# A change to a kernel

A Trainium2 kernel in raw Bass. Each change is traced through the code before it is run; then its result is given, and at the end why.

## The inputs

The reference program's inputs, by name, type and shape:

~~~text
x: float32 [6250, 256]
src: int32 [106250]
dst: int32 [106250]
edge_attr_2: float32 [106250, 2]
L0_gnn_W_forward: float32 [64, 256]
L0_gnn_W_reverse: float32 [64, 256]
L0_gnn_attn_forward: float32 [1, 4, 64]
L0_ffn_W_gat: float32 [256, 16]
L0_ffn_att_src: float32 [4, 4]
L0_ffn_att_dst: float32 [4, 4]
L0_ffn_b_gat: float32 [16]
L0_ffn_ln_gamma: float32 [16]
L0_ffn_ln_beta: float32 [16]
L0_ffn_W1: float32 [4, 256, 512]
L0_ffn_b1: float32 [4, 512]
L0_ffn_W2: float32 [4, 512, 256]
L0_ffn_b2: float32 [4, 256]
L0_ffn_edge_index: int32 [2, 131072]
L1_gnn_W: float32 [256, 256]
L1_gnn_b: float32 [256]
L1_gnn_bn_w: float32 [256]
L1_gnn_bn_b: float32 [256]
L1_ffn_router_w1: float32 [256, 128]
L1_ffn_router_b1: float32 [128]
L1_ffn_router_w2: float32 [128, 6]
L1_ffn_router_b2: float32 [6]
L1_ffn_expert_w1: float32 [6, 256, 256]
L1_ffn_expert_b1: float32 [6, 256]
L1_ffn_expert_w2: float32 [6, 256, 256]
L1_ffn_expert_b2: float32 [6, 256]
L1_ffn_expert_w3: float32 [6, 256, 256]
L1_ffn_expert_b3: float32 [6, 256]
~~~

## The kernel

This version passes the check below. Parts that the changes do not touch are left out, as marked.

~~~python
import collections
import concourse.bass as bass
from concourse import mybir
from contextlib import ExitStack
F32 = mybir.dt.float32
I32 = mybir.dt.int32
F32R = mybir.dt.float32r
ALU = mybir.AluOpType
ACT = mybir.ActivationFunctionType
AX = mybir.AxisListType
RED = bass.bass_isa.ReduceOp
P = 128
N = 6250
D = 256
KD = D // P
# ... lines 16 to 18 left out
T = 8
GE = P * T
# ... lines 21 to 23 left out
G2 = E2 // GE
H = 4
# ... lines 26 to 28 left out
W = 2 * P
EX0 = 4
HB = NB // 2
SC = EX0 * H + H
F0 = 512
M0 = F0 // P
# ... lines 35 to 39 left out
    def __init__(self, eng, sem, base=0):
        self.eng, self.sem, self.base, self.n = eng, sem, base, 0
# ... lines 42 to 47 left out
def at(i, k=1):
    return bass.ds(i * k, k)
class Mem:
    order = {}
    def __init__(self, nc, stack, prefix):
        self.nc, self.stack, self.prefix = nc, stack, prefix
# ... lines 54 to 60 left out
    def sb(self, name, shape, dt=F32):
        return self.stack.enter_context(self.nc.sbuf_tensor(f"{self.prefix}_{name}", shape, dt))
    def ps(self, name, shape):
        return self.stack.enter_context(self.nc.psum_tensor(f"{self.prefix}_{name}", shape, F32))
    def sem(self, name):
        self.nums.append(self.waiting.popleft())
        self.sems.append(self.nc.alloc_semaphore(f"{self.prefix}_{name}", self.nums[-1]))
        return self.sems[-1]
def layernorm_stats(nc, prefix, X, rstd, nmr, loads=()):
    with ExitStack() as stack:
# ... lines 71 to 79 left out
        block = stack.enter_context(nc.Block())
        @block.sync
        def _(sp):
            for to, of in loads:
                sp.dma_start(to, of).then_inc(loaded, 16)
# ... lines 85 to 87 left out
        def _(dve):
            EACH = 10
            with dve.Fori(0, NB // EACH) as i:
                for k in range(EACH):
                    n = i * EACH + k
                    last = nc.vector.bn_stats(st[:, at(n), :], X[:, at(n), :])
                last.then_inc(stats_in, 1)
# ... lines 95 to 108 left out
            nc.scalar.activation(t1[:, :], t0[:, :], ACT.Sqrt).then_inc(std_ready, 1)
def normalize_project(nc, prefix, X, rstd, nmr, ident, wproj, out, tcol, table, t_hT, plus=None):
# ... lines 111 to 129 stand in the diff
            with eng.Fori(1, NB // Q) as i:
                for k in range(Q):
                    body(i * Q + k, k)
            for n in range(NB - NB % Q, NB):
                body(n, n % Q)
# ... lines 135 to 158 stand in the diff
            blocks(pe, turn)
            product(NB - 1, (NB - 1) % Q)
        @block.vector
        def _(dve):
            def take(n, k):
# ... lines 164 to 179 stand in the diff
            take(NB - 1, (NB - 1) % Q)
        @block.sync
        def _(sp):
            def rows(n, k):
                sp.wait_ge(out_ready, n + 1)
                sp.dma_start(table[bass.ds((n - 1) * P, W), :].rearrange("(b p) c -> p b c", p=P),
                             out[:, bass.ds(n - 1, 2), 0:tcol]).then_inc(stored, 16)
            def store(n, k):
                if k % 2 == 0:
                    return
                if t_hT is not None:
                    sp.wait_ge(hT_ready, n + 1)
                    pair = n // 2 if isinstance(n, int) else (n - k) // 2 + k // 2
                    sp.dma_start(t_hT[at(pair), :, :].rearrange("a p (k c) -> (a p) k c", k=KD),
                                 hT[k // 2][:, :, :]).then_inc(hT_stored[k // 2], 16)
                rows(n, k)
# ... lines 196 to 203 stand in the diff
        cmp = m.sb("cmp", [P, NB, ex, ex])
        eq = m.sb("eq", [P, NB, ex, ex])
# ... lines 206 to 211 left out
        block = stack.enter_context(nc.Block())
        wide = [P, NB, ex, ex]
        @block.vector
        def _(dve):
# ... lines 216 to 219 left out
            nc.vector.tensor_tensor(d[:, :, :], S[:, :, :], top[:, :].unsqueeze(2).to_broadcast([P, NB, ex]),
                                    ALU.subtract).then_inc(d_ready, 1)
# ... lines 222 to 237 left out
def wait(eng, sem, n):
    if not (isinstance(n, int) and n <= 0):
        eng.wait_ge(sem, n)
# ... lines 241 to 257 left out
        self.first = m.sb("first", [P, G1])
# ... lines 259 to 261 left out
        self.iota = m.sb("iota", [P, W])
# ... lines 263 to 266 left out
        dst = m.sb("dst", [P, G1 * T], I32)
        first = m.sb("first", [P, G1], I32)
# ... lines 269 to 284 left out
        block = stack.enter_context(nc.Block())
# ... lines 286 to 332 left out
def sorted_graph(nc, prefix, table, row, gr, C, ACC, weigh, flag=None):
# ... lines 334 to 336 left out
        rows = [m.sb(f"rows{s}", [P, T, row]) for s in range(2)]
        hot = [m.sb(f"hot{s}", [P, T, P]) for s in range(2)]
# ... lines 339 to 352 left out
        landed = [m.sem(f"landed{s}") for s in range(2)]
# ... lines 354 to 356 left out
        scores_ready = m.sem("scores_ready")
# ... lines 358 to 363 left out
        block = stack.enter_context(nc.Block())
# ... lines 365 to 388 left out
            def group(n, s):
                link = Steps(dve, step, n * STEPS)
                def mark_places():
                    wait(dve, summed, n - 1)
                    nc.vector.tensor_tensor(hot[s][:, :, :], gr.iota[:, 0:P].unsqueeze(1).to_broadcast([P, T, P]),
                                            gr.rel[:, at(n, T)].unsqueeze(2).to_broadcast([P, T, P]),
                                            ALU.is_equal).then_inc(hot_ready, 1)
                if not weigh:
                    mark_places()
                dve.wait_ge(landed[s], (n - s) * (8 * T) + 16 * T)
                put(n + 2, s)
                if weigh:
                    nc.vector.tensor_tensor(prod[:, :, :, :],
                                            rows[s][:, :, :].rearrange("p t (a c) -> p t a c", a=2),
                                            weigh.attr[:, at(n, T), :].unsqueeze(3).to_broadcast([P, T, 2, MC]),
                                            ALU.mult).then_inc(rows_used, 1)
                    mark_places()
                    dve.wait_ge(rows_used, n + 1)
                    wait(dve, val_ready, n)
                    link(nc.vector.tensor_tensor(msg[:, :, :], prod[:, :, 0, :], prod[:, :, 1, :], ALU.add))
                    nsc = msg[:, :, OF:MC]
                    link.mark(nc.vector.tensor_tensor(weigh.smax[:, :, :], weigh.smax[:, :, :], nsc, ALU.max))
                    link(nc.vector.scalar_tensor_tensor(sco[:, :, :], nsc, 0.2, nsc, ALU.mult, ALU.max))
                    assert link.n == STEPS
                    nc.vector.tensor_tensor(sco[:, :, :], sco[:, :, :],
                                            weigh.shift[:, :].unsqueeze(1).to_broadcast([P, T, H]),
                                            ALU.subtract).then_inc(scores_ready, 1)
                    dve.wait_ge(weights_ready, n + 1)
                    for hd in range(H):
                        last = nc.vector.tensor_tensor(
                            val[s][:, :, hd * OF:(hd + 1) * OF], msg[:, :, 0:OF],
                            val[s][:, :, H * OF + hd:H * OF + hd + 1].to_broadcast([P, T, OF]), ALU.mult)
                    last.then_inc(val_ready, 1)
                wait(dve, moved, n - 1)
                nc.vector.tensor_scalar(move[s][:, :], gr.diff[:, :], gr.off[:, at(n)], None,
                                        ALU.is_equal).then_inc(move_ready, 1)
                if not (isinstance(n, int) and n < 2):
                    add_sums(n - 2, s)
# ... lines 427 to 439 left out
            def group(n, s):
                if weigh:
                    act.wait_ge(scores_ready, n + 1)
                    wait(act, summed, n - 1)
                    nc.scalar.activation(val[s][:, :, H * OF:C], sco[:, :, :], ACT.Exp).then_inc(weights_ready, 1)
                if not (isinstance(n, int) and n < 1):
                    take_window(n - 1, 1 - s)
# ... lines 447 to 460 left out
            def group(n, s):
                pe.wait_ge(hot_ready, n + 1)
                if weigh:
                    pe.wait_ge(val_ready, n + 1)
                else:
                    pe.wait_ge(landed[s], (n - s) * (8 * T) + 16 * T)
                wait(pe, wsum_ready, n - 1)
                for t in range(T):
                    last = nc.tensor.matmul(psW[s][:, 0:C], hot[s][:, t, :], val[s][:, t, :],
                                            start=(t == 0), stop=(t == T - 1))
                last.then_inc(summed, 1)
                if not (isinstance(n, int) and n < 1):
                    onto_blocks(n - 1, 1 - s)
# ... lines 474 to 481 left out
        rows = m.sb("rows", [P, T, row])
        hot = m.sb("hot", [P, T, W])
# ... lines 484 to 497 left out
        landed = m.sem("landed")
        scores_ready = m.sem("scores_ready")
# ... lines 500 to 503 left out
        block = stack.enter_context(nc.Block())
# ... lines 505 to 593 left out
        block = stack.enter_context(nc.Block())
# ... lines 595 to 626 left out
        block = stack.enter_context(nc.Block())
# ... lines 628 to 649 left out
        block = stack.enter_context(nc.Block())
# ... lines 651 to 660 left out
        block = stack.enter_context(nc.Block())
# ... lines 662 to 677 left out
def source_range(nc, prefix, keep, best, wide_range):
    with ExitStack() as stack:
        m = Mem(nc, stack, prefix)
        V = EX0 * H
# ... lines 682 to 689 left out
        block = stack.enter_context(nc.Block())
# ... lines 691 to 711 left out
def segment_max(nc, prefix, keep, best, table_src, t_edge, src_in, dst_in, flag):
    with ExitStack() as stack:
        m = Mem(nc, stack, prefix)
        V = EX0 * H
        src = m.sb("src", [P, (G2 + 2) * T], I32)
        dst = m.sb("dst", [P, (G2 + 2) * T], I32)
# ... lines 718 to 720 left out
        rows = m.sb("rows", [P, T, V + H])
# ... lines 722 to 730 left out
        landed = m.sem("landed")
# ... lines 732 to 735 left out
        block = stack.enter_context(nc.Block())
# ... lines 737 to 741 left out
        def _(sp):
            def body():
                sp.dma_start(src[:, :], src_in).then_inc(loaded, 16)
                sp.dma_start(dst[:, :], dst_in).then_inc(loaded, 16)
# ... lines 746 to 754 left out
        def _(pool):
            def body():
                nc.gpsimd.iota(pidi[:, :], pattern=[[0, 1]], base=0, channel_multiplier=1).then_inc(pid_done, 1)
                with pool.Fori(0, G2) as g:
                    pool.wait_ge(staged, g + 1)
                    pool.sem_inc(pool_turn, 1)
                    for t in range(T):
# ... lines 762 to 764 left out
                        ).then_inc(landed, 16)
            when(pool, flag, body)
        @block.vector
        def _(dve):
            def body():
# ... lines 770 to 775 left out
                with dve.Fori(0, G2) as g:
# ... lines 777 to 779 left out
                    dve.wait_ge(landed, g * (16 * T) + 16 * T)
# ... lines 781 to 785 left out
                    with dve.Fori(0, NB) as b:
# ... lines 787 to 794 left out
                        link(nc.vector.tensor_reduce(top[:, 0, :], cand[:, :, :].rearrange("p e h -> p h e"), AX.X,
                                                     ALU.max))
# ... lines 797 to 803 stand in the diff
        t0 = m.sb("t0", [P, NB, H])
        t1 = m.sb("t1", [P, NB, H])
        rows = m.sb("rows", [P, NB, 2 * H])
        step = m.sem("step")
        rows_ready = m.sem("rows_ready")
# ... lines 809 to 815 stand in the diff
            link = Steps(dve, step)
            link(nc.vector.tensor_tensor(t1[:, :, :], keep[:, :, V:V + H], keep[:, :, V + H:], ALU.add))
            link(nc.vector.tensor_tensor(t0[:, :, :], keep[:, :, V + H:], best[:, :, :], ALU.add))
            nc.vector.tensor_copy(rows[:, :, 0:H], keep[:, :, V + H:]).then_inc(rows_ready, 1)
# ... lines 820 to 825 stand in the diff
            link(nc.vector.tensor_tensor(A[:, :, 0:V].rearrange("p n (h e) -> p n h e", e=EX0),
                                         keep[:, :, 0:V].rearrange("p n (h e) -> p n h e", e=EX0),
# ... lines 828 to 833 stand in the diff
        def _(sp):
# ... lines 835 to 854 stand in the diff
        val = m.sb("val", [P, T, SC])
        part = [m.sb(f"part{k}", [P, T, SC], F32R) for k in range(2)]
        wide = [[m.sb(f"wide{s}{k}", [P, TH, HB, SC], F32R) for k in range(2)] for s in range(2)]
        zero = m.sb("zero", [P, HB * SC], F32R)
        hT = m.sb("hT", [P, KD, W])
# ... lines 860 to 867 stand in the diff
        gathering = m.sem("gathering")
        landed = [m.sem(f"landed{s}") for s in range(2)]
        rows_used = m.sem("rows_used")
        scores_ready = m.sem("scores_ready")
        weights_ready = m.sem("weights_ready")
        val_ready = m.sem("val_ready")
        high_ready = m.sem("high_ready")
        wide_ready = m.sem("wide_ready")
# ... lines 876 to 881 stand in the diff
        hid_ready = m.sem("hid_ready")
        y_made = m.sem("y_made")
        y_ready = m.sem("y_ready")
        y_stored = [m.sem(f"y_stored{s}") for s in range(2)]
        block = stack.enter_context(nc.Block())
# ... lines 887 to 904 stand in the diff
            sp.dma_start(dst[:, :], dst_in).then_inc(loaded, 16)
            with sp.Fori(0, HB) as i:
                for e in range(EX0):
                    sp.wait_ge(y_ready, i * EX0 + (e + 1))
                    sp.dma_start(t_y[at(i), :, e, :].rearrange("a p c -> (a p) c"),
                                 y[e % 2][:, :, :].rearrange("p q d -> p (q d)")).then_inc(y_stored[e % 2], 16)
            for s in range(2):
                sp.wait_ge(y_stored[s], 16 * (UNITS // 2))
        @block.gpsimd
        def _(pool):
            def gather(n, s):
                pool.wait_ge(staged, n * 2 + 2)
                wait(pool, rows_used, n - 1)
# ... lines 918 to 923 stand in the diff
                        ).then_inc(landed[s], 16)
            pairs(pool, G2, gather)
        @block.vector
        def _(dve):
# ... lines 928 to 961 stand in the diff
                                        val[:, :, V:].unsqueeze(3).to_broadcast([P, T, H, EX0]),
                                        ALU.mult).then_inc(rows_used, 1)
                dve.wait_ge(high_ready, n + 1)
# ... lines 965 to 971 stand in the diff
                        last = nc.vector.tensor_tensor(
                            wide[half][k][:, :, :, :],
                            hoth[:, half * TH:(half + 1) * TH, :].unsqueeze(3).to_broadcast([P, TH, HB, SC]),
                            part[k][:, half * TH:(half + 1) * TH, :].unsqueeze(2).to_broadcast([P, TH, HB, SC]),
                            ALU.mult)
                    last.then_inc(wide_ready, 1)
            def take(u, e):
# ... lines 979 to 985 stand in the diff
                if not (isinstance(u, int) and u < 2):
                    take(u - 2, (e - 2) % EX0)
            def tail():
                take(UNITS - 2, 2)
# ... lines 990 to 995 stand in the diff
                nc.vector.tensor_tensor(AGG[:, :, half, :], AGG[:, :, half, :],
                                        sums[:, half, 0:HB * SC].rearrange("p (n c) -> p n c", c=SC),
# ... lines 998 to 1000 left out
        def _(act):
# ... lines 1002 to 1019 stand in the diff
                    hidden(u - 1, (e - 1) % EX0)
                if e == 0:
                    if isinstance(u, int):
# ... lines 1023 to 1063 stand in the diff
                last = nc.tensor.matmul(sums[:, b, 0:HB * SC], zero[:, 0:P], zero[:, :], start=False, stop=True)
            last.then_inc(summed, 1)
def add_experts(nc, prefix, X, GT, t_y):
    with ExitStack() as stack:
# ... lines 1068 to 1071 left out
        block = stack.enter_context(nc.Block())
# ... lines 1073 to 1081 left out
        def _(sp):
            def pair(n, s):
                wait(sp, added, (n - 2) * (2 * EX0))
                sp.dma_start(y[s][:, :, :, :].rearrange("p e q d -> p (e q d)"),
                             t_y[at(n), :, :, :].rearrange("a p e c -> (a p) (e c)")).then_inc(y_in[s], 16)
# ... lines 1087 to 1103 left out
def routing_scores(nc, prefix, AGG, b_gat, gamma, beta, S):
    with ExitStack() as stack:
        m = Mem(nc, stack, prefix)
        V = EX0 * H
# ... lines 1108 to 1116 left out
        block = stack.enter_context(nc.Block())
# ... lines 1118 to 1144 left out
def experts(nc, prefix, X, HT, GT, ex, sizes, weights, biases, out_bias, funcs, out_dram):
    with ExitStack() as stack:
        m = Mem(nc, stack, prefix)
        L = len(sizes)
        hid = [[m.sb(f"hid{l}{s}", [P, sizes[l], W]) for s in range(2)] for l in range(L)]
        psH = [m.ps(f"psH{s}", [P, W]) for s in range(4)]
        psY = [m.ps(f"psY{s}", [P, D]) for s in range(4)]
# ... lines 1152 to 1160 left out
        hid_ready = m.sem("hid_ready")
        y_ready = m.sem("y_ready")
# ... lines 1163 to 1165 left out
        block = stack.enter_context(nc.Block())
        @block.tensor
        def _(pe):
            pe.sem_inc(y_ready, 4)
            with pe.Fori(0, HB) as i:
                for l, e in order:
                    if l > 0:
                        pe.wait_ge(hid_ready, i * PER + (pos[l - 1, e] + sizes[l - 1] + 4))
                    if l < L:
                        for j in range(sizes[l]):
# ... lines 1176 to 1182 left out
                            last.then_inc(made, 1)
                    else:
                        for q in range(2):
                            c = 2 * e + q
                            pe.wait_ge(y_added, i * (2 * ex) + (c + 1))
                            for k in range(sizes[-1]):
                                last = nc.tensor.matmul(psY[c % 4][:, :], hid[-1][e % 2][:, k, q * P:(q + 1) * P],
                                                        weights[L][:, e, k, :], start=(k == 0),
                                                        stop=(k == sizes[-1] - 1))
                            last.then_inc(y_ready, 1)
        @block.scalar
        def _(act):
            act.sem_inc(hid_ready, 4)
            with act.Fori(0, HB) as i:
                for l, e in order:
                    if l == L:
                        continue
                    act.wait_ge(y_ready, i * (2 * ex) + (2 * e + 2))
                    for j in range(sizes[l]):
                        c = pos[l, e] + j
                        act.wait_ge(made, i * PER + (c + 1))
                        nc.scalar.activation(hid[l][e % 2][:, j, :], psH[c % 4][:, :], funcs[l],
                                             bias=biases[l][:, e, j:j + 1]).then_inc(hid_ready, 1)
        @block.vector
        def _(dve):
            dve.sem_inc(y_added, 4)
            with dve.Fori(0, HB) as i:
# ... lines 1210 to 1217 left out
                for e in range(ex):
                    for q in range(2):
                        b = i * 2 + q
                        c = 2 * e + q
                        dve.wait_ge(y_ready, i * (2 * ex) + (c + 5))
# ... lines 1223 to 1236 left out
                sp.dma_start(out_dram[VB * P:N, :], X[0:VR, VB, :]).then_inc(stored, 16)
                sp.wait_ge(stored, 16 * (VB // 2 + 1))
# ... lines 1239 to 1245 stand in the diff
        psH = [m.ps(f"psH{s}", [P, W]) for s in range(2)]
        psL = [m.ps(f"psL{s}", [P, 2, EX1]) for s in range(2)]
        h_ready = m.sem("h_ready")
        h_turned = m.sem("h_turned")
        HT_ready = m.sem("HT_ready")
        made = m.sem("made")
        hid_ready = m.sem("hid_ready")
        logits_ready = m.sem("logits_ready")
# ... lines 1254 to 1257 left out
        block = stack.enter_context(nc.Block())
# ... lines 1259 to 1262 left out
        def after(n, k):
            return not isinstance(n, int) or n >= k
        @block.scalar
# ... lines 1266 to 1287 stand in the diff
                for k in range(KD):
                    last = nc.tensor.matmul(psH[s][:, :], w1[:, k, :], HT[:, k, at(n, W)],
                                            start=(k == 0), stop=(k == KD - 1))
                last.then_inc(made, 1)
            def logits(n, s):
                pe.wait_ge(hid_ready, n + 1)
                pe.wait_ge(logits_taken, n + 1)
                for q in range(2):
                    last = nc.tensor.matmul(psL[s][:, q, :], hid[s][:, q * P:(q + 1) * P], w2[:, :],
                                            start=True, stop=True)
                last.then_inc(logits_ready, 1)
            def pair(n, s):
                for q in range(2):
                    b = n * 2 + q
# ... lines 1302 to 1308 stand in the diff
                if after(n, 2):
                    logits(n - 2, s)
            groups(pe, pair)
            hidden(HB - 1, 0)
            logits(HB - 2, 1)
            logits(HB - 1, 0)
# ... lines 1315 to 1321 stand in the diff
            def pair(n, s):
                for q in range(2):
                    b = n * 2 + q
                    dve.wait_ge(h_turned, b + 1)
                    nc.vector.tensor_copy(HT[:, :, at(b, P)], psT[q][:, :, :]).then_inc(HT_ready, 1)
                if after(n, 2):
                    take(n - 2, s)
            dve.sem_inc(logits_taken, 2)
# ... lines 1330 to 1335 left out
            nc.vector.tensor_tensor(LG[:, :, :], LG[:, :, :], top[:, :].unsqueeze(2).to_broadcast(full),
                                    ALU.subtract).then_inc(d_ready, 1)
# ... lines 1338 to 1368 left out
        block = stack.enter_context(nc.Block())
# ... lines 1370 to 1442 left out
def score_columns(nc, prefix, wf, attn, wproj, wgat, att, wg):
    with ExitStack() as stack:
        m = Mem(nc, stack, prefix)
        V = EX0 * H
# ... lines 1447 to 1450 left out
        block = stack.enter_context(nc.Block())
# ... lines 1452 to 1472 left out
def gnn_ffn(nc, x_in, src1, dst1, first1, attr, w_msg, w_rows, attn_t, w_gat, att, b_gat, gamma, beta,
            e0_w1, e0_b1, e0_w2, e0_b2, src2, dst2, w_gin, b_gin, bn_w, bn_b, r_w1, r_b1, r_w2, r_b2,
            e1_w1, e1_b1, e1_w2, e1_b2, e1_w3, e1_b3, out):
    V = EX0 * H
    t_msg = nc.dram_tensor("t_msg", [NB * P, 2 * MC], F32).ap()
    t_src = nc.dram_tensor("t_src", [NB * P, V + H], F32).ap()
    t_dst = nc.dram_tensor("t_dst", [NB * P, 2 * H], F32).ap()
    t_hT = nc.dram_tensor("t_hT", [HB, P, KD * W], F32).ap()
    t_y = nc.dram_tensor("t_y", [HB, P, EX0, 2 * D], F32).ap()
    t_edge = nc.dram_tensor("t_edge", [GE * (H + 1)], F32).ap()
    t_row = nc.dram_tensor("t_row", [NB * P, D], F32).ap()
    with ExitStack() as whole:
        g = Mem(nc, whole, "all")
        X = g.sb("X", [P, NB, D])
        rstd = g.sb("rstd", [P, NB])
        nmr = g.sb("nmr", [P, NB])
        ident = g.sb("ident", [P, P])
        tri = g.sb("tri", [P, EX1, EX1])
        wg = g.sb("wg", [P, KD, V + 2 * H])
        gr = Graph(g)
# ... lines 1493 to 1526 left out
        with ExitStack() as layer:
            a = Mem(nc, layer, "l0f")
            S = a.sb("S", [P, NB, EX0])
            GT = a.sb("GT", [P, NB, EX0])
            with ExitStack() as part:
# ... lines 1532 to 1537 stand in the diff
                b2 = q.sb("b2", [P, EX0, D])
                with ExitStack() as projection:
                    r = Mem(nc, projection, "rkeep")
                    keep = r.sb("keep", [P, NB, V + 2 * H])
                    best = r.sb("best", [P, NB, H])
                    wide_range = r.sb("wide_range", [P, 1], I32)
                    layernorm_stats(nc, "ln1", X, rstd, nmr, [
                        (small[k][:, :], v.partition_broadcast(P)) for k, v in enumerate((b_gat, gamma, beta))] + [
                        (w1[:, :, :, :], e0_w1), (w2[:, :, :, :], e0_w2), (b1[:, :, :], e0_b1),
                        (b2[:, :, :], e0_b2.partition_broadcast(P))])
# ... lines 1548 to 1555 stand in the diff
        with ExitStack() as layer:
            a = Mem(nc, layer, "l1g")
# ... lines 1558 to 1568 left out
        with ExitStack() as layer:
            a = Mem(nc, layer, "l1f")
            HT = a.sb("HT", [P, KD, NB * P])
# ... lines 1572 to 1577 left out
            w1 = a.sb("w1", [P, EX1, KD, D])
            w2 = a.sb("w2", [P, EX1, KD, D])
            w3 = a.sb("w3", [P, EX1, KD, D])
            b1 = a.sb("b1", [P, EX1, KD])
            b2 = a.sb("b2", [P, EX1, KD])
# ... lines 1583 to 1604 left out
    src, dst = i["src"], i["dst"]
# ... lines 1606 to 1640 left out
~~~

## The check

Each version is built for the chip and then run in the instruction-level simulator with its race detector on. The run must end, and the outputs must be finite and agree with the reference within bounds. A version can fail by a data race, a semaphore race, a deadlock, NaN or inf, wrong values, a read of memory that it has not written, or a refusal by the build. The simulator fills memory that was never written with NaN and refuses most reads of bytes that still belong to an earlier tile.

## Change 1, to the kernel above

~~~diff
--- before.py
+++ after.py
@@ -111,19 +111,19 @@
     with ExitStack() as stack:
         m = Mem(nc, stack, prefix)
         ncol = wproj.shape[-1]
-        h = [m.sb(f"h{s}", [P, D]) for s in range(2)]
-        hT = [m.sb(f"hT{s}", [P, KD, W]) for s in range(2)]
-        psT = [m.ps(f"psT{s}", [P, KD, P]) for s in range(2)]
-        psO = [m.ps(f"psO{s}", [P, ncol]) for s in range(2)]
+        h = [m.sb(f"h{s}", [P, D]) for s in range(4)]
+        hT = [m.sb(f"hT{s}", [P, KD, W]) for s in range(4)]
+        psT = [m.ps(f"psT{s}", [P, KD, P]) for s in range(4)]
+        psO = [m.ps(f"psO{s}", [P, ncol]) for s in range(4)]
         h_ready = m.sem("h_ready")
         h_turned = m.sem("h_turned")
         hT_ready = m.sem("hT_ready")
         projected = m.sem("projected")
         out_ready = m.sem("out_ready")
-        hT_stored = [m.sem(f"hT_stored{s}") for s in range(2)]
+        hT_stored = [m.sem(f"hT_stored{s}") for s in range(4)]
         stored = m.sem("stored")
         block = stack.enter_context(nc.Block())
-        Q = 4
+        Q = 8
         def blocks(eng, body):
             for k in range(Q):
                 body(k, k)
@@ -135,24 +135,24 @@
         @block.scalar
         def _(act):
             def rows(n, k):
-                wait(act, h_turned, n - 1)
-                nc.scalar.activation(h[k % 2][:, :], X[:, at(n), :], ACT.Identity, bias=nmr[:, at(n)],
+                wait(act, h_turned, n - 3)
+                nc.scalar.activation(h[k % 4][:, :], X[:, at(n), :], ACT.Identity, bias=nmr[:, at(n)],
                                      scale=rstd[:, at(n)]).then_inc(h_ready, 1)
             blocks(act, rows)
         @block.tensor
         def _(pe):
             def product(n, k):
                 pe.wait_ge(hT_ready, n + 1)
-                wait(pe, out_ready, n - 1)
+                wait(pe, out_ready, n - 3)
                 for j in range(KD):
-                    last = nc.tensor.matmul(psO[k % 2][:, :], hT[k // 2][:, j, (k % 2) * P:(k % 2 + 1) * P],
+                    last = nc.tensor.matmul(psO[k % 4][:, :], hT[k // 2][:, j, (k % 2) * P:(k % 2 + 1) * P],
                                             wproj[:, j, :], start=(j == 0), stop=(j == KD - 1))
                 last.then_inc(projected, 1)
             def turn(n, k):
                 pe.wait_ge(h_ready, n + 1)
-                wait(pe, hT_ready, n - 1)
+                wait(pe, hT_ready, n - 3)
                 for j in range(KD):
-                    last = nc.tensor.transpose(psT[k % 2][:, j, :], h[k % 2][:, j * P:(j + 1) * P], ident[:, :])
+                    last = nc.tensor.transpose(psT[k % 4][:, j, :], h[k % 4][:, j * P:(j + 1) * P], ident[:, :])
                 last.then_inc(h_turned, 1)
                 if not (isinstance(n, int) and n < 1):
                     product(n - 1, (k - 1) % Q)
@@ -164,16 +164,16 @@
                 dve.wait_ge(projected, n + 1)
                 if plus is not None:
                     to, b = plus
-                    nc.vector.tensor_tensor(to[:, at(n), :], psO[k % 2][:, :].unsqueeze(1),
+                    nc.vector.tensor_tensor(to[:, at(n), :], psO[k % 4][:, :].unsqueeze(1),
                                             b[:, :].unsqueeze(1), ALU.add)
-                nc.vector.tensor_copy(out[:, at(n), :], psO[k % 2][:, :].unsqueeze(1)).then_inc(out_ready, 1)
+                nc.vector.tensor_copy(out[:, at(n), :], psO[k % 4][:, :].unsqueeze(1)).then_inc(out_ready, 1)
             def turned(n, k):
                 dve.wait_ge(h_turned, n + 1)
-                wait(dve, projected, n - 3)
+                wait(dve, projected, n - 7)
                 if t_hT is not None and not (isinstance(n, int) and n < Q):
                     dve.wait_ge(hT_stored[k // 2], (n - k) * (16 // Q))
                 nc.vector.tensor_copy(hT[k // 2][:, :, (k % 2) * P:(k % 2 + 1) * P],
-                                      psT[k % 2][:, :, :]).then_inc(hT_ready, 1)
+                                      psT[k % 4][:, :, :]).then_inc(hT_ready, 1)
                 if not (isinstance(n, int) and n < 1):
                     take(n - 1, (k - 1) % Q)
             blocks(dve, turned)
@@ -196,8 +196,8 @@
             blocks(sp, store)
             sp.wait_ge(stored, 16 * HB)
             if t_hT is not None:
-                for s in range(2):
-                    sp.wait_ge(hT_stored[s], 16 * ((HB + 1 - s) // 2))
+                for s in range(4):
+                    sp.wait_ge(hT_stored[s], 16 * ((HB + 3 - s) // 4))
 def gates(nc, prefix, S, GT, ex, tri):
     with ExitStack() as stack:
         m = Mem(nc, stack, prefix)
@@ -797,7 +797,7 @@
                         link.mark(nc.vector.tensor_tensor(best[:, at(b), :], best[:, at(b), :], top[:, :, :], ALU.max))
                         assert link.n == EACH
             when(dve, flag, body)
-def routing_tables(nc, prefix, keep, best, table_dst, AGG):
+def routing_tables(nc, prefix, keep, best, table_dst, tab, AGG):
     with ExitStack() as stack:
         m = Mem(nc, stack, prefix)
         V = EX0 * H
@@ -809,7 +809,9 @@
         own_ready = m.sem("own_ready")
         weight_ready = m.sem("weight_ready")
         stored = m.sem("stored")
-        block = stack.enter_context(nc.Block())
+        high_ready = m.sem("high_ready")
+        block = stack.enter_context(nc.Block())
+        by_half = rows[:, :, :].rearrange("p (i a) c -> p a i c", a=2)
         A = AGG[:, :, :, :].rearrange("p n a c -> p (n a) c")
         @block.vector
         def _(dve):
@@ -820,6 +822,8 @@
             nc.vector.scalar_tensor_tensor(rows[:, :, H:], t0[:, :, :], 0.2, t0[:, :, :], ALU.mult,
                                            ALU.max).then_inc(rows_ready, 1)
             dve.wait_ge(rows_ready, 2)
+            dve.wait_ge(high_ready, 1)
+            nc.vector.tensor_tensor(tab[1][:, :, :, :], by_half, tab[0][:, :, :, :], ALU.subtract)
             link(nc.vector.scalar_tensor_tensor(t0[:, :, :], t1[:, :, :], 0.2, t1[:, :, :], ALU.mult, ALU.max))
             nc.vector.tensor_tensor(t0[:, :, :], t0[:, :, :], rows[:, :, H:], ALU.subtract).then_inc(own_ready, 1)
             dve.wait_ge(weight_ready, 1)
@@ -828,6 +832,8 @@
                                          A[:, :, V:].unsqueeze(3).to_broadcast([P, NB, H, EX0]), ALU.mult))
         @block.scalar
         def _(act):
+            act.wait_ge(rows_ready, 2)
+            nc.scalar.activation(tab[0][:, :, :, :], by_half, ACT.Copy).then_inc(high_ready, 1)
             act.wait_ge(own_ready, 1)
             nc.scalar.activation(A[:, :, V:], t0[:, :, :], ACT.Exp).then_inc(weight_ready, 1)
         @block.sync
@@ -835,20 +841,27 @@
             sp.wait_ge(rows_ready, 2)
             sp.dma_start(table_dst.rearrange("(n p) c -> p n c", p=P), rows[:, :, :]).then_inc(stored, 16)
             sp.wait_ge(stored, 16)
-def routing_with_experts(nc, prefix, table_src, table_dst, src_in, dst_in, gr, AGG, t_hT, t_y, w1, b1, w2, b2):
+def routing_with_experts(nc, prefix, table_src, table_dst, tab, src_in, dst_in, gr, ident, AGG, t_hT, t_y,
+                         w1, b1, w2, b2):
     with ExitStack() as stack:
         m = Mem(nc, stack, prefix)
         V = EX0 * H
         TH = T // 2
+        PT = 2
+        LANDED = 16 * (2 * T - PT)
         src = m.sb("src", [P, (G2 + 2) * T], I32)
         dst = m.sb("dst", [P, (G2 + 2) * T], I32)
-        ints = m.sb("ints", [P, G2 * T], I32)
-        lo = m.sb("lo", [P, G2 * T])
+        ints = m.sb("ints", [P, (G2 + 1) * T], I32)
+        lo = m.sb("lo", [P, (G2 + 1) * T])
         hi = m.sb("hi", [P, G2 * T])
         stage = [[m.sb(f"stage{s}{e}", [P, T], I32) for e in range(2)] for s in range(2)]
         rows = [m.sb(f"rows{s}", [P, T, V + H]) for s in range(2)]
         rowd = [m.sb(f"rowd{s}", [P, T, 2 * H]) for s in range(2)]
-        hot = [m.sb(f"hot{s}", [P, T, W], F32R) for s in range(2)]
+        hot_first = [m.sb(f"hot_first{k}", [P, PT, W], F32R) for k in range(4)]
+        hot = [m.sb(f"hot{s}", [P, T - PT, W], F32R) for s in range(2)]
+        identr = m.sb("identr", [P, P], F32R)
+        hotT = m.sb("hotT", [P, PT, 2, P], F32R)
+        chosen = m.sb("chosen", [P, PT, HB, 2 * H])
         hoth = m.sb("hoth", [P, T, HB])
         sco = m.sb("sco", [P, T, H])
         sc2 = m.sb("sc2", [P, T, H])
@@ -860,8 +873,10 @@
         hid = [m.sb(f"hid{s}", [P, M0, W]) for s in range(2)]
         y = [m.sb(f"y{s}", [P, 2, D]) for s in range(2)]
         sums = m.ps("sums", [P, 2, 512])
-        psH = [m.ps(f"psH{j}", [P, W]) for j in range(M0)]
-        psY = [m.ps(f"psY{s}", [P, 2, D]) for s in range(2)]
+        psH = [m.ps(f"psH{j}", [P, W]) for j in range(M0 - 1)]
+        psY = m.ps("psY", [P, 2, D])
+        psT = m.ps("psT", [P, PT, 2, P])
+        psG = m.ps("psG", [P, PT, HB, 2 * H])
         loaded = m.sem("loaded")
         step = m.sem("step")
         staged = m.sem("staged")
@@ -876,6 +891,12 @@
         summed = m.sem("summed")
         added = m.sem("added")
         zero_ready = m.sem("zero_ready")
+        first_ready = m.sem("first_ready")
+        first_turned = m.sem("first_turned")
+        hotT_ready = m.sem("hotT_ready")
+        picked = m.sem("picked")
+        psG_used = m.sem("psG_used")
+        rowd_chosen = m.sem("rowd_chosen")
         hoth_ready = m.sem("hoth_ready")
         hT_in = m.sem("hT_in")
         hid_made = m.sem("hid_made")
@@ -887,18 +908,19 @@
         UNITS = HB * EX0
         def steps(eng, group, unit, tail):
             for e in range(EX0):
-                group(e, e % 2)
+                group(e, e)
                 unit(e, e)
             with eng.Fori(1, HB) as i:
                 for e in range(EX0):
-                    group(i * EX0 + e, e % 2)
+                    group(i * EX0 + e, e)
                     unit(i * EX0 + e, e)
             group(UNITS, 0)
             tail()
-            group(UNITS + 1, 1)
-            with eng.Fori(UNITS // 2 + 1, G2 // 2) as j:
-                for s in range(2):
-                    group(j * 2 + s, s)
+            for k in range(1, 4):
+                group(UNITS + k, k)
+            with eng.Fori(UNITS // 4 + 1, G2 // 4) as j:
+                for k in range(4):
+                    group(j * 4 + k, k)
         @block.sync
         def _(sp):
             sp.dma_start(src[:, :], src_in).then_inc(loaded, 16)
@@ -918,6 +940,8 @@
                 pool.sem_inc(gathering, 1)
                 for t in range(T):
                     for k, (to, table) in enumerate(((rows, table_src), (rowd, table_dst))):
+                        if k == 1 and t < PT:
+                            continue
                         pool.indirect_dma_start(
                             out=to[s][:, t, :], out_offset=None, in_=table,
                             in_offset=bass.IndirectOffsetOnAxis(ap=stage[s][k][:, t:t + 1], axis=0),
@@ -928,34 +952,51 @@
             nc.vector.memset(zero[:, :].bitcast(F32), 0.0).then_inc(zero_ready, 1)
             dve.wait_ge(loaded, 32)
             link = Steps(dve, step)
-            link(nc.vector.tensor_single_scalar(ints[:, :], dst[:, 0:G2 * T], W - 1, ALU.bitwise_and))
+            link(nc.vector.tensor_single_scalar(ints[:, :], dst[:, 0:(G2 + 1) * T], W - 1, ALU.bitwise_and))
             link(nc.vector.tensor_copy(lo[:, :], ints[:, :]))
-            link(nc.vector.tensor_single_scalar(ints[:, :], dst[:, 0:G2 * T], 8, ALU.arith_shift_right))
-            link(nc.vector.tensor_copy(hi[:, :], ints[:, :]))
+            link(nc.vector.tensor_single_scalar(ints[:, :], dst[:, 0:(G2 + 1) * T], 8, ALU.arith_shift_right))
+            link(nc.vector.tensor_copy(hi[:, :], ints[:, 0:G2 * T]))
+            link(nc.vector.tensor_copy(identr[:, :], ident[:, :]))
             setup = link.n
             def put(n, s):
                 for k, (of, end) in enumerate(((src, N - 1), (dst, NB * P - 1))):
                     nc.vector.tensor_scalar(stage[s][k][:, :], of[:, at(n, T)], end, 0,
                                             ALU.min, ALU.max).then_inc(staged, 1)
-            LINKS = 2
-            def group(n, s):
+            LINKS = 3
+            def mark_first(n, k):
+                for t in range(PT):
+                    last = nc.vector.tensor_scalar(hot_first[k][:, t, :], gr.iota[:, :], lo[:, at(n * T + t)],
+                                                   None, ALU.is_equal)
+                last.then_inc(first_ready, 1)
+            def group(n, k):
+                s = k % 2
                 link = Steps(dve, step, n * LINKS + setup)
                 wait(dve, summed, n * 2 - 2)
-                for t in range(T):
-                    nc.vector.tensor_scalar(hot[s][:, t, :], gr.iota[:, :], lo[:, at(n * T + t)], None,
+                for t in range(PT, T):
+                    nc.vector.tensor_scalar(hot[s][:, t - PT, :], gr.iota[:, :], lo[:, at(n * T + t)], None,
                                             ALU.is_equal)
                 wait(dve, wide_ready, n * 2)
                 nc.vector.tensor_tensor(hoth[:, :, :], gr.iota[:, 0:HB].unsqueeze(1).to_broadcast([P, T, HB]),
                                         hi[:, at(n, T)].unsqueeze(2).to_broadcast([P, T, HB]),
                                         ALU.is_equal).then_inc(hoth_ready, 1)
-                dve.wait_ge(landed[s], (n - s) * (16 * T) + 32 * T)
+                dve.wait_ge(picked, n + 1)
+                dve.wait_ge(hoth_ready, n + 1)
+                nc.vector.tensor_tensor(chosen[:, :, :, :], psG[:, :, :, :],
+                                        hoth[:, 0:PT, :].unsqueeze(3).to_broadcast([P, PT, HB, 2 * H]),
+                                        ALU.mult).then_inc(psG_used, 1)
+                dve.wait_ge(psG_used, n + 1)
+                nc.vector.tensor_reduce(rowd[s][:, 0:PT, :], chosen[:, :, :, :].rearrange("p t i c -> p t c i"),
+                                        AX.X, ALU.add).then_inc(rowd_chosen, 1)
+                dve.wait_ge(rowd_chosen, n + 1)
+                dve.wait_ge(landed[s], (n - s) * (LANDED // 2) + LANDED)
                 link(nc.vector.tensor_tensor(sco[:, :, :], rows[s][:, :, V:], rowd[s][:, :, 0:H], ALU.add))
                 link(nc.vector.scalar_tensor_tensor(sc2[:, :, :], sco[:, :, :], 0.2, sco[:, :, :],
                                                     ALU.mult, ALU.max))
+                link(nc.vector.tensor_tensor(sc2[:, :, :], sc2[:, :, :], rowd[s][:, :, H:], ALU.subtract))
                 assert link.n == LINKS
-                nc.vector.tensor_tensor(sc2[:, :, :], sc2[:, :, :], rowd[s][:, :, H:],
-                                        ALU.subtract).then_inc(scores_ready, 1)
+                nc.vector.tensor_scalar(sc2[:, :, :], sc2[:, :, :], 0.0, None, ALU.min).then_inc(scores_ready, 1)
                 put(n + 2, s)
+                mark_first(n + 1, (k + 1) % 4)
                 dve.wait_ge(weights_ready, n + 1)
                 nc.vector.tensor_tensor(val[:, :, 0:V].rearrange("p t (h e) -> p t h e", e=EX0),
                                         rows[s][:, :, 0:V].rearrange("p t (h e) -> p t h e", e=EX0),
@@ -965,7 +1006,6 @@
                 nc.vector.tensor_tensor(part[1][:, :, :], val[:, :, :], part[0][:, :, :],
                                         ALU.subtract).then_inc(val_ready, 1)
                 dve.wait_ge(val_ready, n + 1)
-                dve.wait_ge(hoth_ready, n + 1)
                 for half in range(2):
                     wait(dve, summed, n * 2 + half - 1)
                     for k in range(2):
@@ -979,7 +1019,7 @@
                 s = e % 2
                 dve.wait_ge(y_made, u + 1)
                 wait(dve, y_stored[s], (u - s) * 8)
-                nc.vector.tensor_tensor(y[s][:, :, :], psY[s][:, :, :],
+                nc.vector.tensor_tensor(y[s][:, :, :], psY[:, :, :],
                                         b2[:, e, :].unsqueeze(1).to_broadcast([P, 2, D]),
                                         ALU.add).then_inc(y_ready, 1)
             def unit(u, e):
@@ -990,6 +1030,7 @@
                 take(UNITS - 1, 3)
             put(0, 0)
             put(1, 1)
+            mark_first(0, 0)
             steps(dve, group, unit, tail)
             dve.wait_ge(summed, G2 * 2 + 1)
             for half in range(2):
@@ -1002,18 +1043,23 @@
             def load_hT(i):
                 act.dma_start(hT[:, :, :].rearrange("p k c -> p (k c)"),
                               t_hT[at(i), :, :].rearrange("a p c -> (a p) c")).then_inc(hT_in, 16)
-            def group(n, s):
+            def turn_first(n):
+                act.wait_ge(first_turned, n + 1)
+                wait(act, picked, n)
+                nc.scalar.activation(hotT[:, :, :, :], psT[:, :, :, :], ACT.Copy).then_inc(hotT_ready, 1)
+            def group(n, k):
                 act.wait_ge(scores_ready, n + 1)
                 wait(act, val_ready, n)
                 nc.scalar.activation(val[:, :, V:], sc2[:, :, :], ACT.Exp).then_inc(weights_ready, 1)
                 act.wait_ge(rows_used, n + 1)
                 wait(act, wide_ready, n * 2)
                 nc.scalar.activation(part[0][:, :, :], val[:, :, :], ACT.Copy).then_inc(high_ready, 1)
+                turn_first(n + 1)
             def hidden(u, e):
                 wait(act, y_made, u - 1)
                 for j in range(M0):
                     act.wait_ge(hid_made, u * M0 + (j + 1))
-                    nc.scalar.activation(hid[e % 2][:, j, :], psH[j][:, :], ACT.Gelu,
+                    nc.scalar.activation(hid[e % 2][:, j, :], psH[j % (M0 - 1)][:, :], ACT.Gelu,
                                          bias=b1[:, e, j:j + 1]).then_inc(hid_ready, 1)
             def unit(u, e):
                 if not (isinstance(u, int) and u < 1):
@@ -1023,41 +1069,66 @@
                         load_hT(0)
                     else:
                         load_hT(u // EX0)
+            turn_first(0)
             steps(act, group, unit, lambda: hidden(UNITS - 1, EX0 - 1))
         @block.tensor
         def _(pe):
-            def group(n, s):
+            def turn_first(n, k):
+                pe.wait_ge(first_ready, n + 1)
+                wait(pe, hotT_ready, n)
+                for t in range(PT):
+                    for b in range(2):
+                        last = nc.tensor.matmul(psT[:, t, b, :], hot_first[k][:, t, b * P:(b + 1) * P], identr[:, :],
+                                                start=True, stop=True)
+                last.then_inc(first_turned, 1)
+            def pick_first(n):
+                pe.wait_ge(hotT_ready, n + 1)
+                wait(pe, psG_used, n)
+                for t in range(PT):
+                    for b in range(2):
+                        for part_ in range(2):
+                            last = nc.tensor.matmul(psG[:, t, :, :].rearrange("p i c -> p (i c)"), hotT[:, t, b, :],
+                                                    tab[part_][:, b, :, :].rearrange("p i c -> p (i c)"),
+                                                    start=b == 0 and part_ == 0, stop=b == 1 and part_ == 1)
+                last.then_inc(picked, 1)
+            def group(n, k):
                 first = isinstance(n, int) and n == 0
+                turn_first(n + 1, (k + 1) % 4)
                 for half in range(2):
                     pe.wait_ge(wide_ready, n * 2 + (half + 1))
-                    for t in range(TH):
-                        for k in range(2):
+                    for t in range(half * TH, (half + 1) * TH):
+                        place = hot_first[k][:, t, :] if t < PT else hot[k % 2][:, t - PT, :]
+                        for part_ in range(2):
                             for b in range(2):
                                 last = nc.tensor.matmul(
-                                    sums[:, b, 0:HB * SC], hot[s][:, half * TH + t, b * P:(b + 1) * P],
-                                    wide[half][k][:, t, :, :].rearrange("p n c -> p (n c)"),
-                                    start=first and half == 0 and t == 0 and k == 0, stop=False)
+                                    sums[:, b, 0:HB * SC], place[:, b * P:(b + 1) * P],
+                                    wide[half][part_][:, t - half * TH, :, :].rearrange("p n c -> p (n c)"),
+                                    start=first and t == 0 and part_ == 0, stop=False)
                     last.then_inc(summed, 1)
+                    if half == 0:
+                        pick_first(n + 1)
             def hidden(u, e):
                 pe.wait_ge(hT_in, (u - e) * (16 // EX0) + 16)
                 for j in range(M0):
-                    wait(pe, hid_ready, u * M0 + (j - M0 + 1))
+                    wait(pe, hid_ready, u * M0 + (j - (M0 - 1) + 1 if j in (0, M0 - 1) else j - M0 + 1))
                     for k in range(KD):
-                        last = nc.tensor.matmul(psH[j][:, :], w1[:, e, k, j * P:(j + 1) * P], hT[:, k, :],
+                        last = nc.tensor.matmul(psH[j % (M0 - 1)][:, :], w1[:, e, k, j * P:(j + 1) * P], hT[:, k, :],
                                                 start=(k == 0), stop=(k == KD - 1))
                     last.then_inc(hid_made, 1)
             def rows_of(u, e):
                 pe.wait_ge(hid_ready, u * M0 + M0)
-                wait(pe, y_ready, u - 1)
+                wait(pe, y_ready, u)
                 for q in range(2):
                     for k in range(M0):
-                        last = nc.tensor.matmul(psY[e % 2][:, q, :], hid[e % 2][:, k, q * P:(q + 1) * P],
+                        last = nc.tensor.matmul(psY[:, q, :], hid[e % 2][:, k, q * P:(q + 1) * P],
                                                 w2[:, e, k, :], start=(k == 0), stop=(k == M0 - 1))
                 last.then_inc(y_made, 1)
             def unit(u, e):
                 hidden(u, e)
                 if not (isinstance(u, int) and u < 1):
                     rows_of(u - 1, (e - 1) % EX0)
+            turn_first(0, 0)
+            pick_first(0)
             steps(pe, group, unit, lambda: rows_of(UNITS - 1, EX0 - 1))
             pe.wait_ge(zero_ready, 1)
             for b in range(2):
@@ -1239,7 +1310,7 @@
 def turn_and_route(nc, prefix, X, rstd, nmr, ident, HT, w1, b1, w2, b2, LG):
     with ExitStack() as stack:
         m = Mem(nc, stack, prefix)
-        h = [m.sb(f"h{s}", [P, D]) for s in range(2)]
+        h = [[m.sb(f"h{s}{q}", [P, D]) for q in range(2)] for s in range(2)]
         hid = [m.sb(f"hid{s}", [P, W]) for s in range(2)]
         top = m.sb("top", [P, NB])
         psT = [m.ps(f"psT{s}", [P, KD, P]) for s in range(2)]
@@ -1266,22 +1337,24 @@
         def _(act):
             def hidden(n, s):
                 act.wait_ge(made, n + 1)
-                wait(act, logits_ready, n - 1)
+                act.wait_ge(logits_ready, n + 1)
                 nc.scalar.activation(hid[s][:, :], psH[s][:, :], ACT.Relu, bias=b1[:, 0:1]).then_inc(hid_ready, 1)
             def pair(n, s):
                 for q in range(2):
                     b = n * 2 + q
-                    wait(act, h_turned, b - 1)
-                    nc.scalar.activation(h[q][:, :], X[:, at(b), :], ACT.Identity, bias=nmr[:, at(b)],
+                    wait(act, h_turned, b - 3)
+                    nc.scalar.activation(h[s][q][:, :], X[:, at(b), :], ACT.Identity, bias=nmr[:, at(b)],
                                          scale=rstd[:, at(b)]).then_inc(h_ready, 1)
-                if after(n, 1):
-                    hidden(n - 1, 1 - s)
+                if after(n, 2):
+                    hidden(n - 2, s)
             groups(act, pair)
+            hidden(HB - 2, 1)
             hidden(HB - 1, 0)
             act.wait_ge(d_ready, 1)
             nc.scalar.activation(LG[:, :, :], LG[:, :, :], ACT.Exp).then_inc(exp_ready, 1)
         @block.tensor
         def _(pe):
+            pe.sem_inc(logits_ready, 2)
             def hidden(n, s):
                 pe.wait_ge(HT_ready, n * 2 + 2)
                 wait(pe, hid_ready, n - 1)
@@ -1302,7 +1375,7 @@
                     pe.wait_ge(h_ready, b + 1)
                     wait(pe, HT_ready, b - 1)
                     for k in range(KD):
-                        last = nc.tensor.transpose(psT[q][:, k, :], h[q][:, k * P:(k + 1) * P], ident[:, :])
+                        last = nc.tensor.transpose(psT[q][:, k, :], h[s][q][:, k * P:(k + 1) * P], ident[:, :])
                     last.then_inc(h_turned, 1)
                 if after(n, 1):
                     hidden(n - 1, 1 - s)
@@ -1315,7 +1388,7 @@
         @block.vector
         def _(dve):
             def take(n, s):
-                dve.wait_ge(logits_ready, n + 1)
+                dve.wait_ge(logits_ready, n + 3)
                 nc.vector.tensor_tensor(LG[:, at(n, 2), :], psL[s][:, :, :],
                                         b2[:, :].unsqueeze(1).to_broadcast([P, 2, EX1]),
                                         ALU.add).then_inc(logits_taken, 1)
@@ -1532,6 +1605,7 @@
                 q = Mem(nc, part, "rout")
                 AGG = q.sb("AGG", [P, HB, 2, SC])
                 small = [q.sb(f"small{k}", [P, V]) for k in range(3)]
+                tab = [q.sb(f"tab{k}", [P, 2, HB, 2 * H], F32R) for k in range(2)]
                 w1 = q.sb("w1", [P, EX0, KD, F0])
                 w2 = q.sb("w2", [P, EX0, M0, D])
                 b1 = q.sb("b1", [P, EX0, M0])
@@ -1548,8 +1622,9 @@
                     normalize_project(nc, "proj1", X, rstd, nmr, ident, wg, keep, V + H, t_src, t_hT)
                     source_range(nc, "srange", keep, best, wide_range)
                     segment_max(nc, "segmax", keep, best, t_src, t_edge, src2, dst2, wide_range)
-                    routing_tables(nc, "rtab", keep, best, t_dst, AGG)
-                routing_with_experts(nc, "rgraph", t_src, t_dst, src2, dst2, gr, AGG, t_hT, t_y, w1, b1, w2, b2)
+                    routing_tables(nc, "rtab", keep, best, t_dst, tab, AGG)
+                routing_with_experts(nc, "rgraph", t_src, t_dst, tab, src2, dst2, gr, ident, AGG, t_hT, t_y,
+                                     w1, b1, w2, b2)
                 routing_scores(nc, "rscore", AGG, *small, S)
                 gates(nc, "gate0", S, GT, EX0, tri)
             add_experts(nc, "addex", X, GT, t_y)
~~~

### Trace

1. The diff in order.
- `normalize_project`: `h`, `hT`, `psT`, `psO`, `hT_stored` go to 4 buffers; Q = 8; waits become n - 3, n - 7 and `16 // Q`.
- `routing_tables`: new `tab[0]` (scalar) and `tab[1]` (vector), with `high_ready`.
- `routing_with_experts`: the first PT = 2 columns of each group take `rowd` from a matmul instead of a gather. New SBUF: `hot_first`, `identr`, `hotT`, `chosen`. New PSUM: `psT`, `psG`. `psH` shrinks from 4 to 3 tiles, `psY` from 2 to 1. Six semaphores are new, `steps` has period 4, and the waits in `hidden` and `rows_of` change.
- `turn_and_route`: `h` goes to 4 buffers, `hidden` on scalar runs one pair later, and `logits_ready` is primed by 2.
- The caller allocates `tab` and passes `tab` and `ident`.

2. `normalize_project`. `NB // EACH` with 10 and `N = 6250` are consistent with NB = 50 and HB = 25. Blocks 0..47 go in six rounds, then 48 and 49 with k = 0, 1. At n = 9, k = 1, `h[1]` was used by block 5 and `h_turned >= 6` covers it. `psT[1]` needs `hT_ready >= 6`, which is n - 3. `psO[1]` needs `out_ready >= 6`. `hT[0]` was read by product 1, and `wait(dve, projected, n - 7)` gives 2. These close.

3. Do the `hT` stores match? `(n - k) * (16 // Q)` at n = 8 is 16, one store. At n = 48 it is 96, the six stores of pairs 0, 4, ..., 20. At the end, `(HB + 3 - s) // 4` gives 7, 6, 6, 6, which is pairs 0..24 modulo 4. It closes.

4. `routing_tables`. Scalar writes `tab[0]` after `rows_ready >= 2`; vector waits `high_ready` 1 before it subtracts. `by_half` maps node block 2i + a to `[p, a, i, c]`. Later `lo = dst & 255` and `hi = dst >> 8` choose the same a, p and i. The high part plus the remainder restores the value in the same way as `part`. No fault in the layout.

5. PSUM in routing. `sums` takes 2 banks, `psH` 3, `psY` 1 (2 KiB), `psT` 2*2*128*4 = 2048 B, `psG` 2*25*8*4 = 1600 B. With a bank per small tile the total is 8. The four `start=True` matmuls in `psT` accumulate nothing. In `psG` the t = 0 group finishes before t = 1 starts; the Trainium skill's PSUM page says a start clears bits, not data. It closes.

6. Operands. The transpose by matmul has K = edges, M = places, N = edges, so `psT` holds [place, edge]. `hotT` as stationary then gives [edge, (i c)]. GpSimd touches no PSUM. `psG` is the only PSUM input of the `chosen` product. All are legal.

7. First-column pipeline at n = 0. Vector runs `mark_first(0, 0)`, so `first_ready` = 1; PE turns, `first_turned` = 1; scalar `turn_first(0)` makes `hotT_ready` = 1; PE picks, `picked` = 1; vector passes `picked >= 1`. Then `mark_first(1, 1)` comes before `weights_ready`, so PE's `turn_first(1, 1)` can proceed. Scalar copies after its `high_ready` increment, and `pick_first(1)` follows half 0 with `psG_used >= 1` already met. No cycle appears.

8. Is `hot_first[(k + 1) % 4]` free? Group n + 1 reuses the tile of group n - 3. `wait(dve, summed, n * 2 - 2)` covers groups up to n - 2. At the end, `mark_first(G2, ..)` reads `lo` at G2 * T and G2 * T + 1, which is inside the new size, (G2 + 1) * T. Closed.

9. Gathers: 16 - 2 = 14 DMAs per group are 224, equal to LANDED. For n = 2 the wait is 2*112 + 224 = 448, two groups. Closed. The loop needs G2 divisible by 4; the line defining E2 is left out, so nothing is concluded.

10. `psY` is single. `rows_of(u)` waits `y_ready >= u`, all earlier takes. `rows_of(u-1)` in unit u needs take(u-2), which vector runs in its unit u after `y_made >= u - 1`. The tail also works.

11. `psH[j % (M0 - 1)]` with M0 = 512/128 = 4: j = 0 and j = 3 share `psH[0]`, j = 1 uses tile 1, j = 2 tile 2. The wait is `hid_ready >= u*4 + x`, with x = j - 2 for j in (0, 3) and x = j - 3 otherwise.
- j = 1: prior user (u-1, 1) needs 4u - 2; the wait is 4u - 2.
- j = 2: needs 4u - 1; the wait is 4u - 1.
- j = 3: prior user (u, 0) needs 4u + 1; the wait is 4u + 1.
- j = 0: prior user is (u-1, 3), whose read raises the count to 4u. The wait is 4u - 2, two short.

12. Does something else order the j = 0 write? Take u = 1, e = 1. PE runs group(1), then `hidden(1, 1)`. Its first matmul waits `hid_ready >= 2` and writes `psH[0]` with `start=True`. Scalar runs group(1), then `hidden(0, 0)`, which reads `psH[0]` for j = 0, `psH[1]`, `psH[2]`, then `psH[0]` again for j = 3, making the count 4. At count 2 the j = 3 read need not have happened.

13. Other waits PE meets before that matmul:
- `hT_in` at u = 1 is (1 - 1)*4 + 16 = 16, the load issued in scalar's unit 0, before `hidden(0)`.
- `hotT_ready >= 3` in `pick_first(2)` comes from scalar's group(1), also before `hidden(0)`.
- `wide_ready` comes from vector, whose group(1) waits on `weights_ready` and `high_ready`, both before `hidden(0)`.
- `rows_of(0)`, with `hid_ready >= 4`, comes after `hidden(1)` on PE.

So nothing orders scalar's read of `psH[0]` for (0, 3) before PE's overwrite. The same holds at u = 2 and u = 3. At e = 0 the new load is issued behind those activations, but scalar does not wait for them before it issues the load. The Trainium skill's PSUM page also makes a PE write and a ScalarE read of one bank and quadrant at once an error.

14. Could the second half of group(1) on PE make it safe by duration? Its matmuls may well outlast four activations, but that is timing, not a semaphore. A race detector goes by the ordering edges.

15. `turn_and_route`. `h[s][q]` has period 4 blocks and waits `h_turned >= b - 3`. Scalar `hidden(n)` waits `logits_ready >= n + 1`, which with the priming of 2 means logits(n - 2) is done with `hid[s]`. Vector takes at n + 3. PE's last hidden(24) waits `hid_ready >= 24 - 1 = 23`, reached by scalar's `hidden(22)` in pair 24. No fault.

16. SBUF. Routing grows by 4096 B for the hot tiles, 512 + 2048 + 1600 B for `identr`, `hotT`, `chosen`, 3200 B for `tab` and 64 B. G1 and G2 are unseen, so the total cannot be formed. A refusal stays possible.

17. Weighing: the missing order on `psH[0]` at j = 0 holds on every schedule and is met at unit 1. Space and divisibility of G2 are only possible faults. The forecast is a data race between PE's write and scalar's read of `psH[0]`.

Verdict before the run: it fails with a data race (chance of passing: 7 in 100).

### Result

The version deadlocked.

~~~text
DeadlockException: Deadlock detected!
simulate(): machine quiescent with 13 timeline(s) still parked — deadlock:
  Core 0: PE waits for ACT, ACT waits for PE.
  The program has branches, so an instruction said to be still to come may never run.
  Core 0: PE is stuck at I-5748 (Matmult, kernel.py:1115): rgraph_hid_ready (Sem240) is 0 and must be >= 1. ACT I-5374 (Activation, kernel.py:1062) would add 1, but comes 3 instructions after I-5371, where ACT is stuck; 31 more instructions would add to it.
  Core 0: ACT is stuck at I-5371 (EventSemaphore, just before kernel.py:1049): rgraph_first_turned (Sem232) is 2 and must be >= 3. PE I-5755 (Matmult, kernel.py:1081) would add 1, but comes 6 instructions after I-5748, where PE is stuck; 14 more instructions would add to it.
  Core 0: PL is stuck at I-3985 (RegisterAlu, just before kernel.py:945): rgraph_staged (Sem218) is 8 and must be >= 10. DVE I-4197 (TensorScalarPtr, kernel.py:963) would add 1, but comes 8 instructions after I-4184, where DVE is stuck; 27 more instructions would add to it.
  Core 0: DVE is stuck at I-4184 (EventSemaphore, just before kernel.py:984): rgraph_picked (Sem234) is 2 and must be >= 3. PE I-5782 (Matmult, kernel.py:1090) would add 1, but comes 31 instructions after I-5748, where PE is stuck; 14 more instructions would add to it.
  Core 0: SP is stuck at I-10469 (FusedRegOps, just before kernel.py:931): rgraph_y_ready (Sem242) is 0 and must be >= 1. DVE I-4213 (TensorTens
~~~

## Trying a fix

The message puts PE in `hidden(0, 0)` at j = 3, waiting for `rgraph_hid_ready` 1 with 0 reached. With `psH[j % (M0 - 1)]`, j = 3 reuses `psH[0]`, so it needs the activation of (0, 0). ACT runs that only in unit 1, after group 1, whose new `turn_first(2)` waits for `first_turned` 3. PE makes that in group 1, behind the stuck unit. DVE waits for `picked` 3 behind both; PL and SP follow, and the SP line is cut. The three-tile `psH` set it off. ACT has to drain `hidden(u)` in the same unit in which PE fills it, which keeps the three tiles. Step 11's separate fault on the same wait, j = 0 passing at 4u - 2 where 4u is needed, is mended with it.

~~~diff
--- before.py
+++ after.py
@@ -1063,6 +1063,4 @@
                                          bias=b1[:, e, j:j + 1]).then_inc(hid_ready, 1)
             def unit(u, e):
-                if not (isinstance(u, int) and u < 1):
-                    hidden(u - 1, (e - 1) % EX0)
                 if e == 0:
                     if isinstance(u, int):
@@ -1070,6 +1068,7 @@
                     else:
                         load_hT(u // EX0)
+                hidden(u, e)
             turn_first(0)
-            steps(act, group, unit, lambda: hidden(UNITS - 1, EX0 - 1))
+            steps(act, group, unit, lambda: None)
         @block.tensor
         def _(pe):
@@ -1111,5 +1110,5 @@
                 pe.wait_ge(hT_in, (u - e) * (16 // EX0) + 16)
                 for j in range(M0):
-                    wait(pe, hid_ready, u * M0 + (j - (M0 - 1) + 1 if j in (0, M0 - 1) else j - M0 + 1))
+                    wait(pe, hid_ready, u * M0 + max(j - M0 + 2, 0))
                     for k in range(KD):
                         last = nc.tensor.matmul(psH[j % (M0 - 1)][:, :], w1[:, e, k, j * P:(j + 1) * P], hT[:, k, :],
~~~

ACT now meets PE in unit u, so j = 3 gets its count 4u + 1 before either engine enters group u + 1. The count 4u for j = 0 comes from ACT's previous unit. `hidden(u)` needs `y_made` u - 1, made in PE's unit u - 1, and `hT` is reloaded only after the earlier `hid_made` waits. The deadlock may have hidden later faults in the rounding or in `turn_and_route`, but none shows in the printed lines, so a pass is likely. Chance of passing: 84 in 100.

The patched version passed the check.

The run confirms that the cycle is gone and that no later fault stops the program; the patched version was not run on a chip. It cures the fault and keeps the three tiles. It gives up ACT's lag of one unit: ACT now enters `group(u + 1)` only after `hidden(u)`, and so after PE's `hidden(u)` matmuls. The same unit is one place for the drain, not the only one: ACT need only run `hidden(u)` before `turn_first(u + 2)`, its first wait for PE's `group(u + 1)`. The new threshold also makes j = 1 and j = 2 wait for 4u, more than their tiles need. With ACT's new order these counts at j = 0, 1 and 2 add nothing: PE's wait for `hotT_ready` in `pick_first(u + 1)` already comes after ACT's `hidden(u - 1)`. The run therefore does not test the j = 0 threshold.

## Why change 1 failed

A wait may name a count only if the engine that raises it can get there without something that the waiter still has to do. The rule comes from the code's own semaphore order. With one tile for each j, PE's waits named only activations of the previous unit, so ACT could run one unit behind. A chip would hang too (not run): the Trainium skill's page on debugging hangs lists unsatisfiable semaphore waits as a cause, and its PSUM page says ScalarE's queue is strict FIFO and matmuls start in program order.

The second fault, at j = 0, has the rule that an overwrite must be ordered after the tile's last read, here by its own wait or by an earlier one.

The trace in hindsight. Step 11's line "j = 3: prior user (u, 0) needs 4u + 1; the wait is 4u + 1" is true but not enough. The step checked that the wait was large enough and never asked whether ACT could raise the count while PE stood there. Step 7 found no cycle, but followed only the first-column semaphores at n = 0 and left the units out. Steps 12 and 13 placed ACT's `hidden(0, 0)` behind its `group(1)` and let PE arrive at `hidden(1, 1)`, so PE's unit 0 was assumed to finish. ACT's `hidden(u - 1, (e - 1) % EX0)` beside PE's `hidden(u, e)` shows the lag before any run.

The missing order at j = 0 follows from the code, but it lies at unit 1, behind the deadlock, so no run shows it. Step 17 was wrong to say it "is met at unit 1". In the patched version `max(j - M0 + 2, 0)` gives 4u for j = 0, which covers the read of (u - 1, 3).

To carry over. When a change cuts the number of PSUM tiles so that one trip reuses a tile, check that the consumer frees it without first passing a wait on the producer's later work, especially where the consumer runs one trip behind. A threshold that matches the last reader shows safety, not progress.
